# A change to a kernel

A Trainium2 kernel in Tile for eight cores. Each change is traced through the code before it is run; then its result is given, and at the end why.

## The inputs

From the reference program:

~~~python
kernel_name = 'mk_cond_resid_d2_seqx_r2_cde14d'
~~~

The reference program's inputs, by name, type and shape, before any split over the cores:

~~~text
x: bfloat16 [8, 1024, 512]
cond_1024: bfloat16 [8, 512]
L0_cond_base_layer: bfloat16 [512, 512]
L0_cond_w1: bfloat16 [512, 512]
L0_cond_b1: bfloat16 [512]
L0_cond_w2: bfloat16 [512, 8192]
L0_cond_b2: bfloat16 [8192]
L0_cond_ln_g: bfloat16 [512]
L0_cond_ln_b: bfloat16 [512]
L1_cond_weight: bfloat16 [512, 512]
~~~

## The kernel

This version passes the check below.

~~~python
import numpy as np
import concourse.bass as bass
from concourse import mybir
from concourse.masks import make_identity
from concourse.libnrt import (
    PhysicalAddress,
    get_dma_mask_from_physical,
    logical_to_physical_core_id,
)
BF = mybir.dt.bfloat16
F32 = mybir.dt.float32
ALU = mybir.AluOpType
ACTF = mybir.ActivationFunctionType
ET = mybir.EngineType
CORES = ("core_a", "core_b", "hbm")
QUADS = ("core_a", "core_b")
def input_shard_spec():
    return {
        "x": (CORES, None, None),
        "L0_cond_w1": (None, QUADS),
        "L0_cond_b1": (QUADS,),
        "L0_cond_w2": (QUADS, "hbm"),
        "L0_cond_b2": ("hbm",),
    }
def _route(src_logical, dst_logical):
    src = logical_to_physical_core_id(src_logical)
    dst = logical_to_physical_core_id(dst_logical)
    pa = PhysicalAddress.from_phys(dst)
    return pa.rid, pa.pnc, get_dma_mask_from_physical(src, dst)
NT = 8
ENGINES = {ET.PE, ET.DVE, ET.Activation, ET.SP, ET.Pool}
RING = 10
LATE = (3, 6, 7)
FIRST = [((1, 2), 0, 256), ((1, 2), 256, 512)] + [(r, 0, 512) for r in ((4, 5), (6, 7), (3,))]
OTHER = [(r, 0, 512) for r in ((1, 2), (4, 5), (3,), (6, 7))]
GROUPS = [FIRST] + [OTHER] * (NT - 1)
def _pieces(rank, mask, c0, c1):
    cols = [(c0, c1)] if rank in LATE else [(c, c + 256) for c in range(c0, c1, 256)]
    parts = max(1, 32 * (c1 - c0) // 512 // (bin(mask).count("1") * len(cols)))
    n = 128 // parts
    return [(slice(p * n, p * n + n), slice(a, b)) for a, b in cols for p in range(parts)]
def kernel(tc, ins, outs):
    nc = tc.nc
    x, cond = ins["x"], ins["cond_1024"]
    base, W = ins["L0_cond_base_layer"], ins["L1_cond_weight"]
    w1, b1, w2, b2 = (ins["L0_cond_" + k] for k in ("w1", "b1", "w2", "b2"))
    ln_g, ln_b = ins["L0_cond_ln_g"], ins["L0_cond_ln_b"]
    out = outs[0]
    with (
        tc.sbuf_pool(name="sb", bufs=1) as sb,
        tc.psum_pool(name="ps", bufs=1) as ps,
    ):
        def psum(tag, shape, dt=F32, bufs=2):
            return ps.tile(shape, dt, name=tag, tag=tag, bufs=bufs)
        def T(name, shape, dt=BF):
            return sb.tile(shape, dt, name=name)
        recv = T("recv", [128, 8, 32])
        got = [T(f"got{g}", [128, 7, 512]) for g in range(NT)]
        osb = [T(f"osb{g}", [128, 512]) for g in range(NT)]
        ident = T("ident", [128, 128])
        c8 = T("c8", [8, 512])
        g4 = T("g4", [128, 4])
        b4 = T("b4", [128, 4])
        w1s = T("w1s", [128, 4, 128])
        b1s = T("b1s", [128, 1])
        b2s = T("b2s", [4, 1024])
        w2s = [T(f"w2s{t}", [128, 1024])[:, :] for t in range(4)]
        ws2 = [T(f"ws{k}", [128, 2, 512]) for k in range(2)]
        ws = [ws2[t // 2][:, t % 2, :] for t in range(4)]
        bs = [T(f"bs{k}", [128, 4, 256]) for k in range(2)]
        xs = [T(f"xs{k}", [128, 512]) for k in range(NT)]
        def xtile(tt):
            return xs[tt][:]
        with tc.collective(
            replica_groups=[list(range(8))], shared_outs=[recv[:], got[0][:]], sems=RING
        ) as cc, tc.manual_schedule(engines=ENGINES):
            warm = T("warm", [128, 512])
            nc.vector.memset(warm[:], 0.0)
            pid = nc.vector.partition_id()
            xv = x[0, :, :].rearrange("(p t) d -> p t d", t=8)
            bv = base[:, :].rearrange("(t p) o -> p t o", t=4)
            Wv = W[:, :].rearrange("(t p) o -> p t o", t=4)
            nc.scalar.preload_act_table(ACTF.Sqrt)
            nc.sync.dma_start(out=ws2[0][:], in_=Wv[:, 0:2, :])
            nc.sync.dma_start(out=c8[:], in_=cond[:, :])
            nc.sync.dma_start(out=w1s[:], in_=w1[:, :].rearrange("(p c) n -> p c n", c=4))
            nc.gpsimd.dma_start(out=b2s[:], in_=b2[:].rearrange("(t f) -> t f", t=4))
            for t in range(4):
                nc.sync.dma_start(out=w2s[t], in_=w2[:, 1024 * t : 1024 * t + 1024])
                if t == 0:
                    nc.sync.dma_start(out=g4[:], in_=ln_g[:].rearrange("(p c) -> p c", c=4))
                if t == 1:
                    nc.sync.dma_start(out=b4[:], in_=ln_b[:].rearrange("(p c) -> p c", c=4))
            for t in (2, 3):
                nc.sync.dma_start(out=ws2[1][:, t - 2 : t - 1, :], in_=Wv[:, t : t + 1, :])
            nc.sync.dma_start(out=xs[0][:], in_=xv[:, 0, :])
            for k in range(2):
                for i in range(0, 4, 2):
                    j = i + 2
                    nc.sync.dma_start(out=bs[k][:, i:j, :], in_=bv[:, i:j, 256 * k : 256 * k + 256])
            mean1 = T("mean1", [128, 128])
            nc.vector.memset(mean1[:], 1.0 / 512)
            eps5 = T("eps5", [128, 1], F32)
            nc.vector.memset(eps5[:], 1e-5)
            one8 = T("one8", [8, 128])
            nc.vector.memset(one8[:], 1.0)
            eps8 = T("eps8", [128, 1], F32)
            nc.vector.memset(eps8[:], 1e-8)
            make_identity(nc, ident[:])
            nc.gpsimd.dma_start(out=b1s[:], in_=b1[:].unsqueeze(1))
            pwm = psum("out", [128, 512])
            def keep_warm(n, cols=512):
                for _ in range(n):
                    nc.tensor.matmul(pwm[:, 0:cols], warm[:, 0:128], warm[:, 0:cols], start=True, stop=True)
            pct = psum("tr", [128, 4, 8], BF)
            for c in range(4):
                nc.tensor.transpose(pct[:, c, :], c8[:, c::4], ident[0:8, 0:8])
            cT = T("cT", [128, 4, 8])
            nc.scalar.copy(cT[:], pct[:])
            wsq = T("wsq", [128, 4, 512])
            nc.scalar.activation(wsq[:, 0, :], ws[0], ACTF.Square)
            zr = T("zr", [128, NT, 128])
            uT = T("uT", [128, 4, 128])
            nc.gpsimd.tensor_tensor(wsq[:, 1, :], ws[1], ws[1], ALU.mult)
            nc.gpsimd.memset(uT[:], 0.0)
            nc.gpsimd.memset(zr[:], 0.0)
            st = T("st", [8, 6], F32)
            nc.vector.bn_stats(st[:], c8[:])
            mv = T("mv", [8, 2], F32)
            nc.vector.bn_aggr(mv[:], st[:])
            std = T("std", [8, 1], F32)
            nc.scalar.activation(std[:], mv[:, 1:2], ACTF.Sqrt, bias=eps5[0:8, :], scale=1.0)
            nc.scalar.preload_act_table(ACTF.Gelu)
            pm = psum("ms", [128, 8])
            for c in range(4):
                nc.tensor.matmul(pm[:], mean1[:], cT[:, c, :], start=c == 0, stop=c == 3)
            pco = psum("tr", [128, 4, 8], BF)
            for t in range(4):
                nc.tensor.transpose(pco[:, t, :], c8[:, t * 128 : t * 128 + 128], ident[0:8, 0:8])
            ysc = T("ysc", [128, 4], F32)
            nc.vector.tensor_scalar(
                ysc[:], pco[:, :, bass.ds(pid, 1)].rearrange("p t o -> p (t o)"),
                float(1.0 / np.sqrt(np.float32(512))), None, ALU.mult,
            )
            rstd = T("rstd", [8, 1], F32)
            nc.vector.reciprocal(rstd[:], std[:])
            ctr = T("ctr", [128, 4, 8])
            nc.vector.tensor_tensor(
                ctr[:], cT[:], pm[:].unsqueeze(1).to_broadcast([128, 4, 8]), ALU.subtract
            )
            rdiag = T("rdiag", [8, 8])
            nc.vector.tensor_scalar(rdiag[:], ident[0:8, 0:8], rstd[:], None, ALU.mult)
            aeT = T("aeT", [128, 4, 8])
            nc.vector.tensor_tensor(aeT[:], ctr[:], g4[:].unsqueeze(2).to_broadcast([128, 4, 8]), ALU.mult)
            ys2 = T("ys2", [128, 4])
            nc.vector.tensor_tensor(ys2[:], ysc[:], ysc[:], ALU.mult)
            pb2 = psum("ms", [128, 8, 4], BF)
            for r in range(8):
                nc.tensor.transpose(pb2[:, r, :], b2s[:, r::8], ident[0:4, 0:4])
            pr = psum("ms", [128, 8])
            nc.tensor.matmul(pr[:], one8[:], rdiag[:], start=True, stop=True)
            rbc = T("rbc", [128, 8], F32)
            nc.vector.tensor_copy(rbc[:], pr[:])
            ph = psum("y0", [128, 8], bufs=1)
            for c in range(4):
                nc.tensor.matmul(ph[:], w1s[:, c, :], aeT[:, c, :], start=c == 0, stop=c == 3)
            pq = psum("y1", [128, 1], bufs=1)
            for c in range(4):
                nc.tensor.matmul(pq[:], w1s[:, c, :], b4[:, c : c + 1], start=c == 0, stop=c == 3)
            hp = T("hp", [128, 8], F32)
            nc.vector.tensor_tensor(hp[:], ph[:], rbc[:], ALU.mult)
            b1f = T("b1f", [128, 1], F32)
            nc.vector.tensor_tensor(b1f[:], pq[:], b1s[:], ALU.add)
            b2q = T("b2q", [128, 4, 8], F32)
            nc.vector.tensor_scalar(b2q[:].rearrange("p t r -> p r t"), pb2[:], 0.25, None, ALU.mult)
            pd = psum("out", [128, 4])
            def norms(t):
                for ob in range(4):
                    nc.tensor.matmul(
                        pd[:, ob : ob + 1], wsq[:, t, ob * 128 : ob * 128 + 128], ys2[:, t : t + 1],
                        start=t == 0 and ob == 0, stop=t == 3 and ob == 3,
                    )
            norms(0)
            norms(1)
            keep_warm(1, 512)
            hT = T("hT", [128, 8])
            nc.scalar.activation(hT[:], hp[:], ACTF.Gelu, bias=b1f[:], scale=1.0)
            nc.scalar.preload_act_table(ACTF.Sqrt)
            N = [T(f"N{t}", [128, 512]) for t in range(4)]
            def scale(t):
                nc.vector.tensor_scalar(N[t][:], ws[t], ysc[:, t : t + 1], None, ALU.mult)
            scale(0)
            send = T("send", [128, 8, 4, 8])
            dbc = T("dbc", [128, 512])
            def factors(t):
                pw = psum(*(("ms", [128, 8, 8, 8]), ("y0", [128, 8, 8, 8], F32, 1), ("y1", [128, 8, 8, 8], F32, 1))[t % 3])
                for r in range(8):
                    nc.tensor.matmul(
                        pw[:, r, :, :], w2s[t][:, r::8],
                        hT[:].unsqueeze(1).to_broadcast([128, 8, 8]), start=True, stop=True,
                    )
                return pw
            def pack(pw, t):
                nc.vector.tensor_tensor(
                    send[:, :, t, :],
                    pw[:, :, 0, :].rearrange("p r b -> p b r"),
                    b2q[:, t, :].unsqueeze(1).to_broadcast([128, 8, 8]),
                    ALU.add,
                )
            pw = factors(0)
            pack(pw, 0)
            pw = factors(1)
            pack(pw, 1)
            scale(1)
            pw = factors(2)
            nc.scalar.activation(wsq[:, 2, :], ws[2], ACTF.Square)
            nc.vector.tensor_tensor(wsq[:, 3, :], ws[3], ws[3], ALU.mult)
            pack(pw, 2)
            pw = factors(3)
            pack(pw, 3)
            scale(2)
            nc.gpsimd.tensor_copy(xs[1][0:1, 0:1], send[0:1, 0, 2, 7:8])
            inc = cc.remote_dma_broadcast_einops(
                recv[:], send[:].rearrange("p b t r -> p b (t r)"),
                remote_sem=cc.sems[0], rearrange="R P S F -> S P R F",
            )
            cc.wait_inc(cc.sems[0], inc, acquire=[recv[:]])
            for k in range(1, NT):
                nc.sync.dma_start(out=xs[k][:], in_=xv[:, k, :])
            xT = [T(f"xT{tt}", [128, 4, 128]) for tt in range(NT)]
            yT = [[T(f"yT{tt}_{k}", [128, 2, 128]) for k in range(2)] for tt in range(NT)]
            zT = [T(f"zT{tt}", [128, 128]) for tt in range(NT)]
            U = T("U", [128, 512])
            rv = recv[:].rearrange("p (q h) (t r) -> p h t q r", h=2, r=8)
            def transpose_x(tt, evacuate=True):
                pt = psum("tr", [128, 4, 128], BF)
                for it in range(4):
                    nc.tensor.transpose(pt[:, it, :], xtile(tt)[:, it * 128 : it * 128 + 128], ident[:])
                if evacuate:
                    nc.scalar.copy(xT[tt][:], pt[:])
                return pt
            def base0(tt, k, ts=range(2), py=None, its=range(4)):
                py = py or psum(f"y{k}", [128, 2, 128], bufs=1)
                for t in ts:
                    for it in its:
                        nc.tensor.matmul(
                            py[:, t, :], bs[k][:, it, t * 128 : t * 128 + 128], xT[tt][:, it, :],
                            start=it == 0, stop=it == 3,
                        )
                return py
            def evac0(tt, k, py):
                nc.vector.scalar_tensor_tensor(
                    yT[tt][k][:], xT[tt][:, 2 * k : 2 * k + 2, :], 2.0, py[:], ALU.mult, ALU.add
                )
            def z_mm(tt):
                pz = psum("ms", [128, 4, 8])
                for it in range(4):
                    nc.tensor.matmul(pz[:], xT[tt][:, it, :], rv[:, 0, it], start=it == 0, stop=it == 3)
                return pz
            def z_sum(tt, pz):
                with nc.allow_low_precision("z is a bf16 matmul operand"):
                    nc.vector.tensor_reduce(
                        zr[:, tt, 0:8], pz[:].rearrange("p q r -> p r q"), mybir.AxisListType.X, ALU.add
                    )
            def z_t(tt, copy=nc.scalar.copy):
                pt = psum("ms", [128, 128], BF)
                nc.tensor.transpose(pt[:], zr[:, tt, :], ident[:])
                copy(zT[tt][:], pt[:])
            PARTS = [(0, 256), (256, 384), (384, 512)]
            def out_banks():
                pa, pb = (psum("out", [128, 256]) for _ in range(2))
                return pa[:], pb[:, 0:128], psum("y1", [128, 128], bufs=1)[:]
            def layer1(tt, k, po, ts):
                for t in ts:
                    nc.tensor.matmul(
                        po[k], yT[tt][t // 2][:, t % 2, :], N[t][:, slice(*PARTS[k])], start=t == 0, stop=False
                    )
            def close1(tt, k, po):
                o = slice(*PARTS[k])
                nc.tensor.matmul(po[k], zT[tt][:], U[:, o], start=False, stop=True)
                nc.vector.tensor_tensor(osb[tt][:, o], po[k], dbc[:, o], ALU.mult)
            pt0 = [psum("tr", [128, 2, 128], BF) for _ in range(2)]
            for it in range(4):
                nc.tensor.transpose(pt0[it // 2][:, it % 2, :], xtile(0)[:, it * 128 : it * 128 + 128], ident[:])
            keep_warm(1, 64)
            nc.scalar.copy(xT[0][:, 0:2, :], pt0[0][:])
            nc.vector.tensor_copy(xT[0][:, 2:4, :], pt0[1][:])
            scale(3)
            norms(2)
            norms(3)
            di = T("di", [128, 4], F32)
            nc.scalar.activation(di[:], pd[:], ACTF.Sqrt, bias=eps8[:], scale=1.0)
            dd = T("dd", [128, 4])
            with nc.allow_low_precision("d is a bf16 matmul operand"):
                nc.vector.reciprocal(dd[:], di[:])
            diag = [T(f"diag{t}", [128, 128]) for t in (1, 2, 3)]
            for t in (1, 2):
                nc.scalar.mul(diag[t - 1][:], ident[:], di[:, t : t + 1])
            nc.gpsimd.tensor_scalar(diag[2][:], ident[:], di[:, 3:4], None, ALU.mult)
            def add_diag(t):
                o = slice(t * 128, t * 128 + 128)
                nc.vector.tensor_tensor(N[t][:, o], N[t][:, o], diag[t - 1][:], ALU.add)
            nc.vector.scalar_tensor_tensor(N[0][:, 0:128], ident[:], di[:, 0:1], N[0][:, 0:128], ALU.mult, ALU.add)
            add_diag(1)
            py = base0(0, 0)
            evac0(0, 0, py)
            py = base0(0, 1, (0,), its=(0, 1))
            pdb = psum("tr", [128, 512])
            for ob in range(4):
                nc.tensor.matmul(
                    pdb[:, ob * 128 : ob * 128 + 128], dd[:, ob : ob + 1].to_broadcast([128, 128]), ident[:],
                    start=True, stop=True,
                )
            nc.scalar.copy(dbc[:], pdb[:])
            for t in (2, 3):
                add_diag(t)
            def u_mm(k, tag):
                pu = psum(tag, [128, 2, 4, 8], bufs=1 if tag == "y0" else 2)
                for t in (2, 3, 0, 1) if k == 0 else range(4):
                    for ob in range(2):
                        c = 256 * k + 128 * ob
                        nc.tensor.matmul(
                            pu[:, ob, :, :], N[t][:, c : c + 128], rv[:, 1, t],
                            start=t == 2 * (1 - k) and ob == 0, stop=t == 3 - 2 * (1 - k) and ob == 1,
                        )
                return pu
            def u_sum(k, pu):
                with nc.allow_low_precision("U is a bf16 matmul operand"):
                    nc.vector.tensor_reduce(
                        uT[:, 2 * k : 2 * k + 2, 0:8], pu[:].rearrange("p b q r -> p b r q"),
                        mybir.AxisListType.X, ALU.add,
                    )
            def u_t(k, tag):
                pt = psum(tag, [128, 2, 128], BF)
                for ob in range(2):
                    nc.tensor.transpose(pt[:, ob, :], uT[:, 2 * k + ob, :], ident[:])
                nc.vector.tensor_copy(U[:, 256 * k : 256 * k + 256], pt[:].rearrange("p a b -> p (a b)"))
            base0(0, 1, (0,), py, its=(2, 3))
            pz = z_mm(0)
            pu0 = u_mm(0, "ms")
            base0(0, 1, (1,), py)
            u_sum(0, pu0)
            z_sum(0, pz)
            evac0(0, 1, py)
            po = out_banks()
            layer1(0, 0, po, (0, 1))
            pu1 = u_mm(1, "y0")
            u_sum(1, pu1)
            u_t(0, "tr")
            z_t(0)
            transpose_x(1)
            u_t(1, "ms")
            layer1(0, 0, po, (2, 3))
            close1(0, 0, po)
            for k in (1, 2):
                layer1(0, k, po, range(4))
                close1(0, k, po)
            for tt in range(NT):
                if tt:
                    po = out_banks()
                    layer1(tt, 0, po, (0, 1))
                    layer1(tt, 1, po, (0, 1))
                    for k in range(3):
                        layer1(tt, k, po, range(4) if k == 2 else (2, 3))
                        close1(tt, k, po)
                    if tt + 1 < NT:
                        z_sum(tt + 1, z_mm(tt + 1))
                if tt + 1 < NT:
                    for k in range(2):
                        evac0(tt + 1, k, base0(tt + 1, k))
                        if k == 0 and tt == 0:
                            z_sum(tt + 1, z_mm(tt + 1))
                    if tt:
                        z_t(tt + 1)
                if tt + 2 < NT:
                    transpose_x(tt + 2)
                if tt == 0:
                    z_t(1, nc.vector.tensor_copy)
            pause = T("pause", [128, 128])
            ov = out[:, :, :].rearrange("b (p t) d -> p b t d", t=8)
            def gather(rows, cc, sems):
                for arm in tc.SwitchCoreId([ET.Pool, ET.SP], n=128):
                    rank = arm.logical % 8
                    root = arm.logical - rank
                    rid, pnc, mask = _route(arm.logical, root)
                    if rank == 0:
                        cc.wait_entry_barrier(synchronizes=[])
                    sent, sources = 0, []
                    groups = [(g, *grp) for g in rows for grp in GROUPS[g]]
                    for sem, (g, ranks, c0, c1) in zip(sems[1:], groups):
                        if rank == 0:
                            if g == 0 and c0 == 0 and ranks[0] == 1:
                                nc.sync.dma_start(out=ov[:, 0, 0, :], in_=osb[0][:])
                            if ranks[-1] == (7 if g else 3) and g + 1 < NT:
                                nc.sync.dma_start(out=ov[:, 0, g + 1, :], in_=osb[g + 1][:])
                            s = got[g][:, ranks[0] - 1 : ranks[-1], c0:c1]
                            masks = {r: _route(root + r, root)[2] for r in ranks}
                            k = sum(bin(m).count("1") * len(_pieces(r, m, c0, c1)) for r, m in masks.items())
                            cc.wait_inc(sem, k, acquire=[s])
                            nc.sync.dma_start(out=ov[:, ranks[0] : ranks[-1] + 1, g, c0:c1], in_=s)
                        elif rank in ranks:
                            if rank in LATE:
                                nc.gpsimd.tensor_copy(pause[:], osb[g][:, 384:512])
                                if g < 2 and (rank == 3) == (g == 0):
                                    nc.gpsimd.tensor_copy(osb[g][0:1, 511:512], pause[0:1, 127:128])
                            for p, o in _pieces(rank, mask, c0, c1):
                                cc.remote_dma(
                                    got[g][p, rank - 1, o], osb[g][p, o], remote_sem=sem, local_sem=sems[0],
                                    pid=pnc, routing_id=rid, dma_engine_mask=mask,
                                )
                                sent += bin(mask).count("1")
                                sources.append(osb[g][p, o])
                    if rank:
                        cc.wait_inc(
                            sems[0], sent, acquire_for_writing=sources, block_collective=rows[-1] == NT - 1
                        )
            gather([0], cc, [cc.sems[n] for n in (9,1,2,3,7,8)])
        for n, rows in enumerate([[g] for g in range(1, NT - 2)] + [[NT - 2, NT - 1]]):
            with tc.collective(
                replica_groups=[list(range(8))], shared_outs=[got[g][:] for g in rows],
                sems=1 + sum(len(GROUPS[g]) for g in rows), stream=f"rows{n % 2}", alternate_barrier_sems=True,
            ) as cc, tc.manual_schedule(engines=ENGINES):
                gather(rows, cc, [cc.sems[-1], *cc.sems[:-1]])
~~~

## The check

Each version is built for the chip and then run in the instruction-level simulator with its race detector on. The run must end, and the outputs must be finite and agree with the reference within bounds. A version can fail by a data race, a semaphore race, a deadlock, NaN or inf, wrong values, a read of memory that it has not written, or a refusal by the build. The simulator fills memory that was never written with NaN and refuses most reads of bytes that still belong to an earlier tile. Tile gives a tile its slot at its first write; tiles of one tag take their slots in the order in which the code first writes them, while other ready work may be reordered; a deadlock over slots is found when the kernel is built.

## Change 1, to the kernel above

~~~diff
--- before.py
+++ after.py
@@ -414,7 +414,7 @@
                         cc.wait_inc(
                             sems[0], sent, acquire_for_writing=sources, block_collective=rows[-1] == NT - 1
                         )
-            gather([0], cc, [cc.sems[n] for n in (9,1,2,3,7,8)])
+            gather([0], cc, [cc.sems[n] for n in (0,1,2,3,4,9)])
         for n, rows in enumerate([[g] for g in range(1, NT - 2)] + [[NT - 2, NT - 1]]):
             with tc.collective(
                 replica_groups=[list(range(8))], shared_outs=[got[g][:] for g in rows],
~~~

### Trace

1. The diff has one hunk, in the call that gathers row block 0. The list `(9,1,2,3,7,8)` becomes `(0,1,2,3,4,9)`. The local semaphore `sems[0]` moves from `cc.sems[9]` to `cc.sems[0]`. The fourth group's semaphore moves from 7 to 4 and the fifth's from 8 to 9. No tile, PSUM tag, shape or slice changes.

2. Index range and pairing. `RING = 10` gives indices 0 to 9, and the new ones are all inside. `zip(sems[1:], groups)` pairs five semaphores with the five entries of `FIRST`: (1,2) columns 0-256 on 1, (1,2) columns 256-512 on 2, (4,5) on 3, (6,7) on 4, (3,) on 9. No group is dropped, and the list is the same in every arm, so sender and root name the same semaphore.

3. Are semaphores 4 and 9 used elsewhere in this collective? The printed uses are `remote_sem=cc.sems[0]`, `cc.wait_inc(cc.sems[0], inc, acquire=[recv[:]])` and the gather list. Index 4 had no user. Index 9 was the local semaphore and is now free for rank 3's remote increments. Each has one group of increments and one wait on rank 0.

4. Counts on the group semaphores. For rank 1 in columns 0-256, `_pieces` gives one column range and 16 // m parts for a mask of m bits, so an m that divides 16 gives 16 increments; with rank 2 the root waits for 32. For rank 3, a LATE rank, one 512-column range gives 32 // m parts and 32 increments. These formulas do not involve the semaphore's index, so they stand.

5. Semaphore 0 now has two uses. First, the broadcast from all cores raises it on every core, and `wait_inc(cc.sems[0], inc, acquire=[recv[:]])` consumes that. Second, each nonzero rank's `remote_dma(... local_sem=sems[0] ...)` raises it on its own core, and `cc.wait_inc(sems[0], sent, acquire_for_writing=sources, ...)` consumes that. Rank 0 neither sends nor does the second wait.

6. Can a local increment help meet the first wait? The sends read `osb[0][p, o]`, which `close1(0, k, po)` writes. That needs `zT[0]` and `U`, which come from `z_mm(0)` and `u_mm`, both reading `rv`, a view of `recv`. Those reads follow the acquire. So a core's first local increment comes after its own first wait has passed, for every rank: rank 1 sending columns 0-256 through `close1(0,0,po)` included, since `U[:, o]` and `zT[0]` are operands there too.

7. Can a late broadcast increment help meet the second wait? The first wait asks for all of `inc`, the amount returned for the broadcast. The Trainium skill's DMA page says that only the full increment shows that all data has landed, and that two DMAs in flight on one semaphore can fill each other's count. Here the two batches are not in flight together on one core: the broadcast's full count has arrived before the first local send can be issued. A slow peer has no broadcast increment left to deliver to a core that passed the first wait.

8. Does the second wait start from the right base? For rank 1, `sent` is 16 + 16 = 32 and the broadcast has already left `inc` on the same semaphore. If `wait_inc` compared with a bare 32, it could pass early and free `osb[0]` while its sends are in flight. The call is phrased as a wait for an increment, and takes `inc` as the broadcast returned it. The body of `wait_inc`, and how it keeps count across arms, is left out; no printed line shows a second wait on one semaphore.

9. What would an early second wait damage? `osb[0]` is written by `close1(0, ...)` and by rank 3's one-element copy, which comes before its sends. Later blocks use `osb[1]` and up, so no visible later write hits these bytes. Semaphore accounting at the collective's end is the remaining exposure.

10. Could the new sharing stall? The second wait adds no new producer: the sends need no event after it, and rank 0's waits still have distinct semaphores. No cycle appears.

11. Weighing: the riskiest access is the reuse of `cc.sems[0]` as `local_sem`. It is closed by `acquire=[recv[:]]` and the data chain from `rv` to `osb[0]`. The doubt is the unprinted accounting of a second wait, which would show as a semaphore race. The printed lines order everything, so the forecast is a pass, with modest confidence.

Verdict before the run: it passes the check (chance of passing: 57 in 100).

### Result

The version passed the check.

## Why change 1 passed

A near version failed with a semaphore race:

~~~text
concourse.bass_interp.WorkerRaceCondition: Worker process crashed during simulation: 1 (exit code 1)
Worker 1 raised bass_rust.SemaphoreRace: core 1 (I-905) increments semaphore 101:collective_0_88 from 16 to 32 and is ordered neither after PE (I-6531)'s wait for it >= 16 nor after core 3 (I-318) (incremented it to 2), core 5 (I-318) (incremented it to 4), core 7 (I-318) (incremented it to 6), core 4 (I-318) (incremented it to 8), core 6 (I-318) (incremented it to 10), core 2 (I-318) (incremented it to 12), core 0 (I-318) (incremented it to 14), core 1 (I-318) (incremented it to 16), which that wait counted: on hardware it may land first and be what that wait saw instead.
~~~

From that version to this one:

~~~diff
--- before.py
+++ after.py
@@ -415,5 +415,5 @@
                             sems[0], sent, acquire_for_writing=sources, block_collective=rows[-1] == NT - 1
                         )
-            gather([0], cc, [cc.sems[n] for n in (4,0,1,2,3,8)])
+            gather([0], cc, [cc.sems[n] for n in (0,1,2,3,4,9)])
         for n, rows in enumerate([[g] for g in range(1, NT - 2)] + [[NT - 2, NT - 1]]):
             with tc.collective(
~~~

The place most likely to break is `cc.sems[0]`, which serves both the broadcast and, as `local_sem=sems[0]`, the senders' own completions. It holds because both kinds of increment reach it on the same core, in a fixed order. A core sends `osb[0]` only after `close1` writes it from `zT[0]` and `U`. Both derive from `rv`, a view of `recv`, whose reads are held for the count by `cc.wait_inc(cc.sems[0], inc, acquire=[recv[:]])`. All 16 broadcast increments (2 from each of 8 cores) are therefore in before the first local one.

The near version's list `(4,0,1,2,3,8)` made index 0 the first `remote_sem=sem`, that of ranks (1,2), columns 0 to 256. Core 1's send then raised the root's semaphore (`_route(arm.logical, root)` sends it there; the message does not name the waiting core). Core 1's chain shows that its own copy of the broadcast arrived, but orders nothing with the root's PE wait. Hence "increments semaphore 101:collective_0_88 from 16 to 32", ordered neither after that wait nor after the eight increments it counted. In the passing list the remote groups use 1, 2, 3, 4 and 9, apart from the broadcast's. The deciding rule, from the message, is that a remote increment which a wait does not count must be ordered after that wait, or after the increments which that wait counts.

On a chip. No chip run of this version is shown, and a pass in the simulator leaves that open.

The trace in hindsight. The forecast was right. Step 6 decided it: a core's first local increment follows its own read of `recv`, through `zT[0]` and `U`. Step 7 rightly adds that no broadcast increment is left by then. The counts in step 4 (16 per early rank in half the columns, 32 for rank 3) recompute correctly. Step 8 rested on the unprinted body of `wait_inc` and left a doubt about the base of the second count. The settled fact that the call declares a further gain closes it, and the clean run agrees. The concern in step 9 about accounting at the collective's end falls with it: announced counts are waited for at the kernel's end.

To carry over. When semaphore indices are reassigned between a broadcast and later point-to-point sends, check for each reused index on which core the later increment lands. A local one may be ordered by that core's own data chain, while a remote one needs to be ordered after the receiver's wait or after the increments that wait counted.
